# Start-up ordering of the Pool constant fills in a hand-synchronised cross-attention and FP6 FFN kernel

A Trainium2 kernel in raw Bass, reviewed for correctness before it was run.

## The reference

~~~python
import numpy as np
import jax
import jax.numpy as jnp
def _softmax(x, axis=-1):
    return jax.nn.softmax(x, axis=axis)
def _gelu(x):
    return jax.nn.gelu(x, approximate=True)
def _silu(x):
    return jax.nn.silu(x)
def _sigmoid(x):
    return jax.nn.sigmoid(x)
def _layernorm(x, axis=-1, eps=1e-05):
    m = jnp.mean(x, axis=axis, keepdims=True)
    v = jnp.var(x, axis=axis, keepdims=True)
    return (x - m) / jnp.sqrt(v + eps)
def _scatter_add(tgt, idx, src, axis=0):
    return tgt.at[idx].add(src)
def _segment_sum(src, seg, n):
    return jax.ops.segment_sum(src, seg, n)
kernel_name = 'mk_xattn_ffn_d1_seqx_r2_d97cf2'
def setup_inputs(seed: int=0):
    np.random.seed(seed)
    _w = jnp.asarray
    def _rec_inputs():
        import jax
        import jax.numpy as jnp
        _rk = jax.random.key(seed)
        x = -0.0005207 + 1.001 * jax.random.normal(jax.random.fold_in(_rk, 1), (8, 1024, 512), jnp.float32)
        _lenS = 1024 - jax.random.randint(jax.random.fold_in(_rk, 7), (8,), 0, max(1, 1024 // 4) + 1, jnp.int32)
        _lenS2 = 2048 - jax.random.randint(jax.random.fold_in(_rk, 8), (8,), 0, max(1, 2048 // 4) + 1, jnp.int32)
        _ctx_1024P = jax.random.normal(jax.random.fold_in(_rk, 11), (8, 16, 512), jnp.float32)
        _ctx_1024c = jax.random.dirichlet(jax.random.fold_in(_rk, 511), 0.3 * jnp.ones((16,), jnp.float32), (8, 2048))
        _ctx_1024t = jnp.einsum('bsk,bkd->bsd', _ctx_1024c, _ctx_1024P)
        _ctx_1024t = _ctx_1024t * jax.lax.rsqrt(jnp.mean(jnp.square(_ctx_1024t)) + 1e-12) * 0.953939
        ctx_1024 = 2.81802e-05 + 1.00001 * (_ctx_1024t + 0.3 * jax.random.normal(jax.random.fold_in(_rk, 611), (8, 2048, 512), jnp.float32))
        _validS = jnp.arange(1024)[None, :] < _lenS[:, None]
        _validS2 = jnp.arange(2048)[None, :] < _lenS2[:, None]
        _causal = jnp.tril(jnp.ones((1024, 1024), dtype=bool))
        mask_BxS2_bf1 = jnp.ones((8, 2048), dtype=bool)
        return (x, ctx_1024, mask_BxS2_bf1)
    x, ctx_1024, mask_BxS2_bf1 = _rec_inputs()
    def _L0_xattn_setup():
        import jax, jax.numpy as jnp
        import numpy as np
        EMB = 512
        HEADS = 16
        HEAD_DIM = EMB // HEADS
        EPS = 1e-05
        def _layer_norm(x, gamma, beta):
            m = jnp.mean(x, axis=-1, keepdims=True)
            v = jnp.mean(jnp.square(x - m), axis=-1, keepdims=True)
            return (x - m) / jnp.sqrt(v + EPS) * gamma + beta
        key = jax.random.key(seed)
        ks = jax.random.split(key, 8)
        B, Tx, Tc = (2, 512, 4096)
        scale = 1.0 / np.sqrt(EMB)
        return {'x': jax.random.normal(ks[0], (B, Tx, EMB), dtype=jnp.float32), 'context': jax.random.normal(ks[1], (B, Tc, EMB), dtype=jnp.float32), 'context_mask': jnp.ones((B, Tc), dtype=bool), 'Wq': jax.random.normal(ks[2], (EMB, EMB), dtype=jnp.float32) * scale, 'Wk': jax.random.normal(ks[3], (EMB, EMB), dtype=jnp.float32) * scale, 'Wv': jax.random.normal(ks[4], (EMB, EMB), dtype=jnp.float32) * scale, 'Wo': jax.random.normal(ks[5], (EMB, EMB), dtype=jnp.float32) * scale, 'bo': jnp.zeros((EMB,), dtype=jnp.float32), 'g1': jnp.ones((EMB,), dtype=jnp.float32), 'b1': jnp.zeros((EMB,), dtype=jnp.float32), 'g2': jnp.ones((EMB,), dtype=jnp.float32), 'b2': jnp.zeros((EMB,), dtype=jnp.float32)}
    _L0_xattn_all = _L0_xattn_setup()
    _L0_xattn_in = {k: v for k, v in _L0_xattn_all.items() if k in ('Wq', 'Wk', 'Wv', 'Wo', 'bo', 'g1', 'b1', 'g2', 'b2')}
    del _L0_xattn_all
    def _L0_ffn_setup():
        import jax, jax.numpy as jnp
        import numpy as np
        BLOCK_SIZE = 32
        FP6_E2M3_MAX = 7.5
        def _build_fp6_e2m3_grid():
            vals = set()
            for bits in range(64):
                s = bits >> 5 & 1
                e = bits >> 3 & 3
                m = bits & 7
                v = m / 8.0 if e == 0 else (1.0 + m / 8.0) * 2.0 ** (e - 1)
                vals.add(-v if s else v)
            return np.array(sorted(vals), dtype=np.float32)
        _GRID = jnp.asarray(_build_fp6_e2m3_grid())
        def _nearest_on_grid(x, grid):
            idx = jnp.clip(jnp.searchsorted(grid, x), 0, grid.shape[0] - 1)
            idx_lo = jnp.maximum(idx - 1, 0)
            v_hi = grid[idx]
            v_lo = grid[idx_lo]
            return jnp.where(jnp.abs(x - v_lo) <= jnp.abs(x - v_hi), v_lo, v_hi)
        def _mx_quantize(t, eps=1e-30):
            rows, K = t.shape
            blocks = t.reshape(rows, K // BLOCK_SIZE, BLOCK_SIZE)
            scales = jnp.maximum(jnp.max(jnp.abs(blocks), axis=-1) / FP6_E2M3_MAX, eps)
            q = _nearest_on_grid(blocks / scales[..., None], _GRID)
            return (q, scales)
        key = jax.random.key(seed)
        k1, k2, k3 = jax.random.split(key, 3)
        x = jax.random.normal(k1, (8, 4096, 512), dtype=jnp.float32)
        weight = jax.random.normal(k2, (512, 512), dtype=jnp.float32) * 0.02
        bias = jax.random.normal(k3, (512,), dtype=jnp.float32) * 0.02
        return {'x': x, 'weight': weight, 'bias': bias}
    _L0_ffn_all = _L0_ffn_setup()
    _L0_ffn_in = {k: v for k, v in _L0_ffn_all.items() if k in ('weight', 'bias')}
    del _L0_ffn_all
    return {'x': x, 'ctx_1024': ctx_1024, 'mask_BxS2_bf1': mask_BxS2_bf1, 'L0_xattn_Wq': _L0_xattn_in['Wq'], 'L0_xattn_Wk': _L0_xattn_in['Wk'], 'L0_xattn_Wv': _L0_xattn_in['Wv'], 'L0_xattn_Wo': _L0_xattn_in['Wo'], 'L0_xattn_bo': _L0_xattn_in['bo'], 'L0_xattn_g1': _L0_xattn_in['g1'], 'L0_xattn_b1': _L0_xattn_in['b1'], 'L0_xattn_g2': _L0_xattn_in['g2'], 'L0_xattn_b2': _L0_xattn_in['b2'], 'L0_ffn_weight': _L0_ffn_in['weight'], 'L0_ffn_bias': _L0_ffn_in['bias']}
def reference(x, ctx_1024, mask_BxS2_bf1, L0_xattn_Wq, L0_xattn_Wk, L0_xattn_Wv, L0_xattn_Wo, L0_xattn_bo, L0_xattn_g1, L0_xattn_b1, L0_xattn_g2, L0_xattn_b2, L0_ffn_weight, L0_ffn_bias):
    import jax
    import jax.numpy as jnp
    def _L0_xattn_ref(x, context, context_mask, Wq, Wk, Wv, Wo, bo, g1, b1, g2, b2):
        import jax, jax.numpy as jnp
        import numpy as np
        EMB = 512
        HEADS = 16
        HEAD_DIM = EMB // HEADS
        EPS = 1e-05
        def _layer_norm(x, gamma, beta):
            m = jnp.mean(x, axis=-1, keepdims=True)
            v = jnp.mean(jnp.square(x - m), axis=-1, keepdims=True)
            return (x - m) / jnp.sqrt(v + EPS) * gamma + beta
        B, Tx, C = x.shape
        Tc = context.shape[1]
        xn = _layer_norm(x, g1, b1)
        cn = _layer_norm(context, g2, b2)
        q = (xn @ Wq.T).reshape(B, Tx, HEADS, HEAD_DIM)
        k = (cn @ Wk.T).reshape(B, Tc, HEADS, HEAD_DIM)
        v = (cn @ Wv.T).reshape(B, Tc, HEADS, HEAD_DIM)
        scores = jnp.einsum('bqhs,bkhs->bhqk', q, k) / np.sqrt(HEAD_DIM)
        scores = jnp.where(context_mask[:, None, None, :], scores, -jnp.inf)
        attn = jax.nn.softmax(scores, axis=-1)
        out = jnp.einsum('bhqk,bkhs->bqhs', attn, v).reshape(B, Tx, C)
        return out @ Wo.T + bo
    def _L0_ffn_ref(x, weight, bias):
        import jax, jax.numpy as jnp
        import numpy as np
        BLOCK_SIZE = 32
        FP6_E2M3_MAX = 7.5
        def _build_fp6_e2m3_grid():
            vals = set()
            for bits in range(64):
                s = bits >> 5 & 1
                e = bits >> 3 & 3
                m = bits & 7
                v = m / 8.0 if e == 0 else (1.0 + m / 8.0) * 2.0 ** (e - 1)
                vals.add(-v if s else v)
            return np.array(sorted(vals), dtype=np.float32)
        _GRID = jnp.asarray(_build_fp6_e2m3_grid())
        def _nearest_on_grid(x, grid):
            idx = jnp.clip(jnp.searchsorted(grid, x), 0, grid.shape[0] - 1)
            idx_lo = jnp.maximum(idx - 1, 0)
            v_hi = grid[idx]
            v_lo = grid[idx_lo]
            return jnp.where(jnp.abs(x - v_lo) <= jnp.abs(x - v_hi), v_lo, v_hi)
        def _mx_quantize(t, eps=1e-30):
            rows, K = t.shape
            blocks = t.reshape(rows, K // BLOCK_SIZE, BLOCK_SIZE)
            scales = jnp.maximum(jnp.max(jnp.abs(blocks), axis=-1) / FP6_E2M3_MAX, eps)
            q = _nearest_on_grid(blocks / scales[..., None], _GRID)
            return (q, scales)
        batch_shape = x.shape[:-1]
        in_features = x.shape[-1]
        x2 = x.astype(jnp.float32).reshape(-1, in_features)
        w2 = weight.astype(jnp.float32)
        xq, xs = _mx_quantize(x2)
        wq, ws = _mx_quantize(w2)
        xd = (xq * xs[..., None]).reshape(x2.shape)
        wd = (wq * ws[..., None]).reshape(w2.shape)
        out = xd @ wd.T + bias
        return out.reshape(*batch_shape, -1)
    x = x + _L0_xattn_ref(_layernorm(x, axis=-1), ctx_1024, mask_BxS2_bf1, L0_xattn_Wq, L0_xattn_Wk, L0_xattn_Wv, L0_xattn_Wo, L0_xattn_bo, L0_xattn_g1, L0_xattn_b1, L0_xattn_g2, L0_xattn_b2)
    x = x + _L0_ffn_ref(_layernorm(x, axis=-1), L0_ffn_weight, L0_ffn_bias)
    return x
_drawn_inputs = setup_inputs
def setup_inputs(seed=0):
    import zlib
    import numpy as np
    out = dict(_drawn_inputs(seed))
    spreads = {'L0_xattn_bo': (0.0, 0.1),
     'L0_xattn_g1': (1.0, 0.2),
     'L0_xattn_b1': (0.0, 0.452),
     'L0_xattn_g2': (1.0, 0.2),
     'L0_xattn_b2': (0.0, 0.1)}
    factors = {'L0_ffn_bias': 3.546}
    for name, (base, spread) in spreads.items():
        noise = np.random.default_rng([zlib.crc32(name.encode()), seed]).standard_normal(out[name].shape)
        drawn = base * np.exp(spread * noise) if base else spread * noise
        out[name] = jnp.asarray(drawn.astype(out[name].dtype))
    for name, factor in factors.items():
        out[name] = (out[name] * factor).astype(out[name].dtype)
    return out
~~~

## The kernel before

This version failed with a data race:

~~~text
RaceCondition: Serialization hazard (Pool instruction with Q7 core 6 writing SBUF partitions 96-111 then Pool instruction with Q7 core 0 writing SBUF partitions 96-111): the earlier instruction is Pool instruction #10 and engine Pool is only synchronized with Pool instructions through #5 when the current instruction issues; two Q7 cores both reading, or both writing, the same 16 SBUF partitions at the same time can corrupt data and hang the Pool engine (seen on trn2 hardware). Make the Pool engine wait for the earlier instruction's completion before it issues the current one.
Earlier instruction:
I-349 :  PL Memset out=[dt.float32@minus_half_set:[[4, 128], [1, 4]]] mode=Const constant=3204448256  update:S[max_scores_reduced]+=2
Current instruction:
I-350 :  PL Memset out=[dt.float16@keys_stacked_set+3145728:[[32768, 2], [1, 32768]]] mode=Const constant=23552  update:S[constants_set]++1
~~~

~~~python
from contextlib import ExitStack, contextmanager
import concourse.bass as bass
from concourse import mybir
F32, F16, F8, U8 = mybir.dt.float32, mybir.dt.float16, mybir.dt.float8e4, mybir.dt.uint8
ALU, ACT, AX = mybir.AluOpType, mybir.ActivationFunctionType, mybir.AxisListType
P = 128
HALF = 512
EPS = 1e-5
MASK_K = MASK_Q = 60000.0
MAX_SCALE = 256.0
BLOCK = 32
FP6_MAX, SCALE_MIN = 7.5, 1e-30
FP8_STEP = 64.0
class Chain:
    def __init__(self, eng, sem):
        self.eng, self.sem, self.base, self.n = eng, sem, 0, 0
    def did(self, ins):
        ins.then_inc(self.sem, 1)
        self.n += 1
    def settle(self):
        self.eng.wait_ge(self.sem, self.base + self.n)
    @contextmanager
    def loop(self, count, per):
        with self.eng.Fori(0, count) as i:
            base, n = self.base, self.n
            self.base, self.n = base + n + i * per, 0
            yield i
            assert self.n == per, (self.n, per)
            self.base, self.n = base, n + count * per
def build(nc, x, ctx_in, mask, wqT, wkT, wvT, woT, bo, affine_in, w, wb, out):
    B, T, D = x.shape
    C = ctx_in.shape[1]
    H, HD = 16, D // 16
    CC = D // P
    G = H * HD // P
    J = P // HD
    assert (T, C, D, CC, G, J) == (1024, 2048, 512, 4, 4, 4)
    KT = C // P
    NU = 2 * G
    QT = HALF // P
    CCH, XCH = C // HALF, T // HALF
    NCH = CCH + XCH
    NB = D // BLOCK
    SCALE = float(HD) ** -0.5
    TT = T // P
    mask_dram = nc.dram_tensor("mask_rows", [B, C], F16, kind="Internal").ap()
    with ExitStack() as es:
        sb = lambda name, shape, dt: es.enter_context(nc.sbuf_tensor(name, shape, dt))
        sem = lambda name: es.enter_context(nc.semaphore(name))
        KA = sb("keys_stacked", [P, H * C], F16)
        QA = sb("queries_stacked", [P, NU * J * HALF], F16)
        V = sb("values", [P, KT * D], F32)
        WQ, WK, WV, WO, WD = (sb(f"w{n}T", [P, CC, D], F32) for n in "qkvod")
        R = sb("region", [P, 8192], F32)
        T4 = [R[:, 2048 * i:2048 * i + 2048].rearrange("p (c t) -> p c t", c=CC) for i in range(2)]
        X4 = R[:, 4096:6144].rearrange("p (n d) -> p n d", n=4)
        KS = R[:, 6144:8192].bitcast(F16).rearrange("p (s g t) -> p s g t", s=2, g=G)
        PR = [R[:, 2048 * i:2048 * i + 2048].rearrange("p (j t) -> p j t", j=J) for i in range(2)]
        AO = R[:, 4096:8192]
        AOg = AO.rearrange("p (g t) -> p g t", g=G)
        X1 = R[:, 0:4096].rearrange("p (i d) -> p i d", i=TT)
        XD = [V[:, D * i:D * i + D] for i in range(2)]
        XDT = [V[:, D * (2 + i):D * (3 + i)].rearrange("p (c t) -> p c t", c=CC) for i in range(2)]
        RL = sb("row_sums_inverse", [P, HALF], F32)
        Y8 = RL[:, 0:P].bitcast(F8)
        VR = [sb(f"v_tile{i}", [P, P], F32) for i in range(2)]
        bo_all, wb_all = V[:, 4 * D:5 * D], V[:, 5 * D:6 * D]
        ident = sb("ident", [P, P], F32)
        ones = sb("ones", [P, HD], F32)
        zeros = sb("zeros", [HD, P], F16)
        affine = sb("affine", [P, 4, CC], F32)
        stats = sb("stats", [P, 4, 6], F32)
        mv = sb("mean_var", [P, 4, 2], F32)
        ve = sb("var_eps", [P, 4], F32)
        rs = sb("rstd", [P, 4], F32)
        mhalf = sb("minus_half", [P, 4], F32)
        mpart = sb("max_parts", [P, 2, J * QT, 2], F32)
        nmax = sb("minus_max", [P, 2, J * QT], F32)
        mT = [sb(f"max_rows{i}", [J * QT, P], F16) for i in range(2)]
        amax, qscale, inv64, scale64 = (sb(n, [P, NB], F32) for n in ("amax", "qscale", "inv64", "scale64"))
        PS = es.enter_context(nc.psum_tensor("banks", [P, 8, HALF], F32))
        MXB = [PS[:, 0:2, :], PS[:, 2:4, :]]
        STB = [PS[:, 4, :], PS[:, 5, :]]
        OB, LB = PS[:, 6, :], PS[:, 7, :]
        block_of = lambda c: PS[:, c, :]
        s_w = sem("weights_loaded")
        s_id = sem("ident_steps")
        s_cst = sem("constants_set")
        s_msk = sem("mask_steps")
        s_mdr = sem("mask_rows_stored")
        s_mk = sem("mask_row_loaded")
        s_x = sem("tokens_loaded")
        s_ve = sem("variance_ready")
        s_rs = sem("rstd_ready")
        s_nx = sem("tokens_normalised")
        s_tp = sem("transposed")
        s_te = sem("transposed_copied")
        s_pj = sem("projected")
        s_k1 = sem("high_part_written")
        s_k2 = sem("low_part_written")
        s_vv = sem("values_written")
        s_kd = sem("stacked_rows_stored")
        s_mxf = sem("max_scores_made")
        s_mxd = sem("max_scores_reduced")
        s_nm = sem("maxima_ready")
        s_mt = sem("maxima_transposed")
        s_mc = sem("maxima_copied")
        s_mr = sem("maxima_row_stored")
        s_st = sem("scores_made")
        s_ex = sem("exponentials_made")
        s_pv = sem("pv_steps_done")
        s_vr = sem("v_tile_copied")
        s_on = sem("unit_normalised")
        s_xl = sem("residual_loaded")
        s_xb = sem("residual_biased")
        s_op = sem("out_projected")
        s_x1 = sem("x1_made")
        s_nz = sem("x1_normalised")
        s_fb = sem("x1_biased")
        s_xd = sem("quantised")
        s_tt = sem("quantised_transposed")
        s_tc = sem("quantised_copied")
        s_ff = sem("ffn_done")
        s_y = sem("y_made")
        s_out = sem("out_stored")
        s_dve = sem("vector_chain")
        blk = es.enter_context(nc.Block())
        @blk.sync
        def _(e):
            e.dma_start(R[0:B, 0:C // 4].bitcast(U8), mask).then_inc(s_w, 16)
            for n, (dst, src) in enumerate(((WK, wkT), (WV, wvT), (WQ, wqT), (WO, woT))):
                e.dma_start(dst[:, :, :], src.rearrange("(c p) n -> p c n", p=P)).then_inc(s_w, 16)
            e.dma_start(affine[:, :, :], affine_in).then_inc(s_w, 16)
            e.dma_start(X4, w.rearrange("(n p) c -> p n c", p=P)).then_inc(s_w, 16)
            e.wait_ge(s_msk, 2)
            e.dma_start(mask_dram, R[0:B, 1024:1024 + C // 2].bitcast(F16)).then_inc(s_mdr, 16)
            e.wait_ge(s_mdr, 16)
            e.wait_ge(s_cst, 2)
            e.wait_ge(s_tt, 4)
            with e.Fori(0, B) as b:
                xb = x[bass.ds(b, 1)].rearrange("a (c n p) d -> p (a c) n d", p=P, n=4)
                cb = ctx_in[bass.ds(b, 1)].rearrange("a (c n p) d -> p (a c) n d", p=P, n=4)
                def load(src, first=False):
                    e.dma_start(X4, src).then_inc(s_x, 16)
                def stack(c):
                    e.wait_ge(s_k2, (b * NCH + c + 1) * G)
                    parts = (0, 0, 1) if c < CCH else (0, 1, 0)
                    for i, part in enumerate(parts):
                        for j in range(J):
                            rows = slice(HD * i, HD * i + HD)
                            dst = KAv[rows, :, j, c * HALF:c * HALF + HALF] if c < CCH else QAv[rows, :, c - CCH, j, :]
                            e.dma_start(dst, KS[HD * j:HD * j + HD, part, :, :]).then_inc(s_kd, 16)
                KAv = KA[:, :].rearrange("p (g j t) -> p g j t", g=G, j=J)
                QAv = QA[:, :].rearrange("p (g q j t) -> p g q j t", g=G, q=2, j=J)
                e.dma_start(KA[3 * HD:3 * HD + 1, :].rearrange("p (h t) -> p h t", h=H),
                            mask_dram[bass.ds(b, 1), :].rearrange("b (o t) -> b o t", o=1)
                            .broadcast_to([1, H, C])).then_inc(s_mk, 16)
                load(cb[:, 0])
                for c in range(NCH):
                    if c + 1 < NCH:
                        e.wait_ge(s_tp, b * (CC * NCH) + CC * (c + 1))
                        load(cb[:, c + 1] if c + 1 < CCH else xb[:, c + 1 - CCH])
                    stack(c)
                with e.Fori(0, NU // 2) as g:
                    for q in range(2):
                        e.wait_ge(s_mc, b * NU + 2 * g + q + 1)
                        e.dma_start(QA[3 * HD + 1:3 * HD + 2, bass.ds((2 * g + q) * J * HALF, J * HALF)]
                                    .rearrange("o (r p) -> o r p", p=P), mT[q][:, :]).then_inc(s_mr, 16)
                e.wait_ge(s_pv, b * (NU * KT) + NU * KT + 2)
                for row, src in ((bo_all, bo), (wb_all, wb)):
                    e.dma_start(row, src.rearrange("(a n) -> a n", a=1).broadcast_to([P, D])).then_inc(s_xl, 16)
                for h in range(2):
                    e.dma_start(X1[:, 4 * h:4 * h + 4, :], xb[:, h]).then_inc(s_xl, 16)
                ob = out[bass.ds(b, 1)].rearrange("a (i p) d -> p (a i) d", p=P)
                for i in range(TT):
                    e.wait_ge(s_y, b * TT + i + 1)
                    e.dma_start(ob[:, i, :], X1[:, i, :]).then_inc(s_out, 16)
                e.wait_ge(s_out, b * (16 * TT) + 16 * TT)
        @blk.gpsimd
        def _(e):
            e.memset(ident[:, :], 0.0).then_inc(s_id, 1)
            e.wait_ge(s_id, 1)
            e.affine_select(out=ident[:, :], in_=ident[:, :], compare_op=ALU.not_equal, fill=1.0, base=0,
                            pattern=[[-1, P]], channel_multiplier=1).then_inc(s_id, 1)
            e.memset(ones[:, :], 1.0).then_inc(s_pv, 2)
            e.memset(zeros[:, :], 0.0).then_inc(s_ex, 2)
            e.memset(mhalf[:, :], -0.5).then_inc(s_mxd, 2)
            e.memset(KA[3 * HD:3 * HD + 2, :], MAX_SCALE).then_inc(s_cst, 1)
            e.memset(QA[3 * HD:3 * HD + 2, :], MASK_Q).then_inc(s_cst, 1)
            e.wait_ge(s_w, 16 * 7)
            e.tensor_copy(R[0:B, 2048:2048 + C], R[0:B, 0:C // 4].bitcast(U8)).then_inc(s_msk, 1)
            e.wait_ge(s_msk, 1)
            e.tensor_scalar(R[0:B, 1024:1024 + C // 2].bitcast(F16), R[0:B, 2048:2048 + C], MASK_K, -MASK_K,
                            ALU.mult, ALU.add).then_inc(s_msk, 1)
            def rstd(count, n=4):
                e.wait_ge(s_ve, count)
                e.tensor_tensor(rs[:, 0:n], ve[:, 0:n], mhalf[:, 0:n], ALU.pow).then_inc(s_rs, 1)
            per = CCH + 2 * XCH + TT
            with e.Fori(0, B) as b:
                with e.Fori(0, CCH + 2 * XCH) as c:
                    rstd(b * per + c + 1)
                e.wait_ge(s_vv, b * KT + KT)
                with e.Fori(0, G) as g:
                    for q in range(2):
                        with e.Fori(0, KT // 2) as k:
                            for u in range(2):
                                s = b * (NU * KT) + (2 * g + q) * KT + 2 * k + u
                                e.wait_ge(s_pv, s + 1)
                                e.tensor_copy(VR[u][:, :], V[:, bass.ds((2 * k + u) * D + g * P, P)]).then_inc(s_vr, 1)
                e.wait_ge(s_xl, b * 64 + 64)
                for i in range(TT + 1):
                    if i < TT:
                        e.tensor_tensor(X1[:, i, :], X1[:, i, :], bo_all, ALU.add).then_inc(s_xb, 1)
                        rstd(b * per + CCH + 2 * XCH + i + 1, 1)
                    if i > 0:
                        e.wait_ge(s_nz, b * TT + i)
                        e.tensor_tensor(X1[:, i - 1, :], X1[:, i - 1, :], wb_all, ALU.add).then_inc(s_fb, 1)
        @blk.vector
        def _(e):
            ch = Chain(e, s_dve)
            def norm_stats(tiles, n, count):
                for i, t in enumerate(tiles):
                    ch.did(e.bn_stats(stats[:, i, :], t))
                ch.settle()
                for i in range(n):
                    ch.did(e.bn_aggr(mv[:, i, :], stats[:, i, :]))
                ch.settle()
                e.tensor_scalar(ve[:, 0:n], mv[:, 0:n, 1], EPS, None, ALU.add).then_inc(s_ve, 1)
                e.wait_ge(s_rs, count)
            def centre(dst, src, i):
                return e.tensor_scalar(dst, src, mv[:, i, 0:1], rs[:, i:i + 1], ALU.subtract, ALU.mult)
            def fp6(t):
                tb = t.rearrange("p (k e) -> p k e", e=BLOCK)
                yb = Y8.rearrange("p (k e) -> p k e", e=BLOCK)
                ch.did(e.tensor_reduce(amax[:, :], tb, AX.X, ALU.max, apply_absolute_value=True))
                ch.settle()
                ch.did(e.tensor_scalar(qscale[:, :], amax[:, :], 1.0 / FP6_MAX, SCALE_MIN, ALU.mult, ALU.max))
                ch.settle()
                ch.did(e.reciprocal(inv64[:, :], qscale[:, :]))
                ch.did(e.tensor_scalar(scale64[:, :], qscale[:, :], FP8_STEP, None, ALU.mult))
                ch.settle()
                ch.did(e.tensor_scalar(inv64[:, :], inv64[:, :], 1.0 / FP8_STEP, None, ALU.mult))
                ch.settle()
                ch.did(e.tensor_tensor(yb, tb, inv64[:, :].rearrange("p (k o) -> p k o", o=1)
                                       .broadcast_to([P, NB, BLOCK]), ALU.mult, saturate=False))
                ch.settle()
                return e.tensor_tensor(tb, yb, scale64[:, :].rearrange("p (k o) -> p k o", o=1)
                                       .broadcast_to([P, NB, BLOCK]), ALU.mult)
            e.wait_ge(s_w, 16 * 7)
            for n in range(4):
                fp6(X4[:, n, :]).then_inc(s_xd, 1)
            per_norm, per_unit, per_tile = 8, 2, 8
            per_batch = CCH * per_norm + XCH * (2 * per_norm + 4) + NU * per_unit + TT * per_tile
            calls = CCH + 2 * XCH + TT
            with ch.loop(B, per_batch) as b:
                def norm(c, twice):
                    tiles = [X4[:, i, :] for i in range(4)]
                    e.wait_ge(s_x, b * (16 * NCH) + 16 * c + 16)
                    k = c if not twice else CCH + 2 * (c - CCH)
                    norm_stats(tiles, 4, b * calls + k + 1)
                    if twice:
                        for i in range(4):
                            ch.did(centre(tiles[i], tiles[i], i))
                        ch.settle()
                        norm_stats(tiles, 4, b * calls + k + 2)
                    for i in range(4):
                        last = centre(tiles[i], tiles[i], i)
                    last.then_inc(s_nx, 1)
                def low_parts(c):
                    for i in range(G):
                        e.wait_ge(s_k1, b * (NCH * G) + G * c + i + 1)
                        e.tensor_tensor(KS[:, 1, i, :], block_of(2 + i), KS[:, 0, i, :],
                                        ALU.subtract).then_inc(s_k2, 1)
                norm(0, False)
                for c in range(NCH):
                    if c + 1 < NCH:
                        norm(c + 1, c + 1 >= CCH)
                    low_parts(c)
                NH = 2 * J * QT * NU
                def max_rows(idx, buf, rows):
                    for r in rows:
                        for h in range(2):
                            e.wait_ge(s_mxf, b * NH + idx + 1)
                            e.tensor_reduce(mpart[:, buf, bass.ds(r, 1), h],
                                            MXB[h], AX.XY, ALU.max).then_inc(s_mxd, 1)
                            idx = idx + 1
                def maxima(buf, n):
                    e.wait_ge(s_mxd, b * NH + first_idx(n) + 2)
                    ch.did(e.tensor_reduce(nmax[:, buf, :], mpart[:, buf, :, :], AX.X, ALU.max, negate=True))
                    ch.settle()
                    e.tensor_scalar(nmax[:, buf, :], nmax[:, buf, :], 1.0 / MAX_SCALE, None, ALU.mult).then_inc(s_nm, 1)
                    e.wait_ge(s_mt, b * NU + n + 1)
                    e.wait_ge(s_mr, 16 * (b * NU + n))
                    e.tensor_copy(mT[buf][:, :], PS[0:J * QT, 3, 0:P]).then_inc(s_mc, 1)
                def first_idx(n):
                    if isinstance(n, int) and n == 0:
                        return 32
                    return 40 + 32 * (n - 1) + 24
                def unit(g, q, last):
                    n = 2 * g + q
                    idx = 40 + 32 * n
                    if not (last and q == 1):
                        with e.Fori(0, J - 1) as k:
                            max_rows(idx + 8 * k, 1 - q, [k * QT + t for t in range(QT)])
                        maxima(1 - q, n + 1)
                        if not last:
                            max_rows(idx + 24, q, [(J - 1) * QT + t for t in range(QT)])
                    e.wait_ge(s_pv, b * (NU * KT) + n * KT + KT + 2)
                    ch.did(e.reciprocal(RL[:, :], LB))
                    ch.settle()
                    e.tensor_tensor(AO[:, bass.ds(n * HALF, HALF)], OB, RL[:, :], ALU.mult).then_inc(s_on, 1)
                max_rows(0, 0, range(J * QT))
                maxima(0, 0)
                max_rows(32, 1, [(J - 1) * QT + t for t in range(QT)])
                with ch.loop(G - 1, 4) as g:
                    unit(g, 0, False)
                    unit(g, 1, False)
                unit(G - 1, 0, True)
                unit(G - 1, 1, True)
                def x1_tile(i):
                    e.wait_ge(s_op, b * TT + i + 1)
                    e.wait_ge(s_xb, b * TT + i + 1)
                    e.tensor_tensor(X1[:, i, :], block_of(i % 2), X1[:, i, :], ALU.add).then_inc(s_x1, 1)
                    e.wait_ge(s_x1, b * TT + i + 1)
                    norm_stats([X1[:, i, :]], 1, b * calls + CCH + 2 * XCH + i + 1)
                    if i >= 2:
                        e.wait_ge(s_tt, 4 + b * TT + i - 1)
                    centre(XD[i % 2], X1[:, i, :], 0).then_inc(s_nz, 1)
                    e.wait_ge(s_nz, b * TT + i + 1)
                    fp6(XD[i % 2]).then_inc(s_xd, 1)
                def y_tile(i):
                    e.wait_ge(s_ff, b * TT + i + 1)
                    e.wait_ge(s_fb, b * TT + i + 1)
                    e.tensor_tensor(X1[:, i, :], block_of(4 + i % 2), X1[:, i, :], ALU.add).then_inc(s_y, 1)
                x1_tile(0)
                for i in range(1, TT):
                    x1_tile(i)
                    y_tile(i - 1)
                y_tile(TT - 1)
        @blk.scalar
        def _(e):
            for n in range(4):
                e.wait_ge(s_tt, n + 1)
                e.activation(WD[:, :, n * P:n * P + P], PS[:, n % 2, :].rearrange("p (c t) -> p c t", c=CC),
                             ACT.Copy).then_inc(s_tc, 1)
            with e.Fori(0, B) as b:
                def turned(c, buf, x_side):
                    for cc in range(CC):
                        e.wait_ge(s_tp, 16 * 1 + b * (4 * NCH) + 4 * c + cc + 1)
                        e.activation(T4[buf][:, cc, :], block_of(cc % 2), ACT.Identity,
                                     bias=affine[:, 2 * x_side + 1, cc:cc + 1],
                                     scale=affine[:, 2 * x_side, cc:cc + 1]).then_inc(s_te, 1)
                def high_parts(c, base):
                    e.wait_ge(s_kd, (b * NCH + c) * (16 * 3 * J))
                    for i in range(G):
                        e.wait_ge(s_pj, b * (8 * CCH + 4 * XCH) + base + i + 1)
                        e.activation(KS[:, 0, i, :], block_of(2 + i), ACT.Copy).then_inc(s_k1, 1)
                def values(c, base):
                    for i in range(4):
                        e.wait_ge(s_pj, b * (8 * CCH + 4 * XCH) + base + 4 + i + 1)
                        e.activation(V[:, bass.ds((4 * c + i) * D, D)], block_of(2 + i), ACT.Copy).then_inc(s_vv, 1)
                turned(0, 0, 0)
                for c in range(NCH):
                    base = 8 * min(c, CCH) + 4 * max(c - CCH, 0)
                    high_parts(c, base)
                    if c + 1 < NCH:
                        turned(c + 1, (c + 1) % 2, int(c + 1 >= CCH))
                    if c < CCH:
                        values(c, base)
                with e.Fori(0, NU * KT // 4) as k:
                    for u in range(4):
                        s = b * (NU * KT) + 4 * k + u
                        e.wait_ge(s_pv, s + 1)
                        for j in range(J):
                            e.wait_ge(s_st, J * s + j + 1)
                            e.activation(PR[u % 2][:, j, :], STB[j % 2], ACT.Exp, scale=SCALE).then_inc(s_ex, 1)
                for i in range(TT):
                    e.wait_ge(s_tt, 4 + b * TT + i + 1)
                    if i >= 2:
                        e.wait_ge(s_ff, b * TT + i - 1)
                    e.activation(XDT[i % 2], block_of(2 + i % 2).rearrange("p (c t) -> p c t", c=CC),
                                 ACT.Copy).then_inc(s_tc, 1)
        @blk.tensor
        def _(e):
            def turn(dst, src):
                for i in range(4):
                    mm = e.transpose(dst[:, i * P:i * P + P], src(i), ident[:, :])
                return mm
            e.wait_ge(s_id, 2)
            for n in range(4):
                e.wait_ge(s_xd, n + 1)
                if n >= 2:
                    e.wait_ge(s_tc, n - 1)
                turn(block_of(n % 2), lambda c: X4[:, n, c * P:c * P + P]).then_inc(s_tt, 1)
            e.wait_ge(s_cst, 2)
            e.wait_ge(s_w, 16 * 7)
            with e.Fori(0, B) as b:
                def turn_chunk(c):
                    e.wait_ge(s_nx, b * NCH + c + 1)
                    for cc in range(CC):
                        k = CC * c + cc
                        if k >= 2:
                            e.wait_ge(s_te, b * (CC * NCH) + k - 1)
                        turn(block_of(cc % 2), lambda i: X4[:, i, cc * P:cc * P + P]).then_inc(s_tp, 1)
                def contract(bank, lhs, rhs):
                    for cc in range(CC):
                        mm = e.matmul(bank, lhs(cc), rhs(cc), start=(cc == 0), stop=(cc == CC - 1))
                    return mm
                turn_chunk(0)
                for c in range(NCH):
                    tok = T4[c % 2]
                    W = WK if c < CCH else WQ
                    e.wait_ge(s_te, b * (CC * NCH) + CC * (c + 1))
                    for i in range(G):
                        if 0 < c <= CCH:
                            e.wait_ge(s_vv, b * KT + 4 * (c - 1) + i + 1)
                        elif c > CCH:
                            e.wait_ge(s_k2, (b * NCH + c - 1) * G + i + 1)
                        contract(block_of(2 + i), lambda cc: W[:, cc, i * P:i * P + P],
                                 lambda cc: tok[:, cc, :]).then_inc(s_pj, 1)
                    if c + 1 < NCH:
                        turn_chunk(c + 1)
                    if c < CCH:
                        for i in range(4):
                            e.wait_ge(s_k2, (b * NCH + c) * G + i + 1)
                            contract(block_of(2 + i), lambda cc: tok[:, cc, i * P:i * P + P],
                                     lambda cc: WV[:, cc, :]).then_inc(s_pj, 1)
                NH = 2 * J * QT * NU
                MXR, STR = 3 * HD + 1, 3 * HD + 2
                def max_row(idx, g, q, j, t):
                    n = 2 * g + q
                    for h in range(2):
                        e.wait_ge(s_mxd, b * NH + idx + h + 1)
                        for k in range(2):
                            mm = e.matmul(MXB[h][:, k, :], QA[0:MXR, bass.ds((n * J + j) * HALF + t * P, P)],
                                          KA[0:MXR, bass.ds((g * J + j) * C + (2 * h + k) * HALF, HALF)],
                                          start=True, stop=True)
                        mm.then_inc(s_mxf, 1)
                def turn_maxima(n, buf):
                    e.wait_ge(s_nm, b * NU + n + 1)
                    e.matmul(PS[0:J * QT, 3, 0:P], nmax[:, buf, :], ident[:, :], start=True, stop=True).then_inc(s_mt, 1)
                def scores(g, q, kt):
                    n = 2 * g + q
                    s = b * (NU * KT) + n * KT + kt
                    for j in range(J):
                        e.wait_ge(s_ex, J * s + j + 1)
                        e.matmul(STB[j % 2], KA[0:STR, bass.ds((g * J + j) * C + kt * P, P)],
                                 QA[0:STR, bass.ds((n * J + j) * HALF, HALF)], start=True, stop=True).then_inc(s_st, 1)
                def weigh(g, q, kt, buf, end):
                    s = b * (NU * KT) + (2 * g + q) * KT + kt
                    e.wait_ge(s_ex, J * s + J + 2)
                    e.wait_ge(s_vr, s + 1)
                    for j in range(J):
                        e.matmul(OB[HD * j:HD * j + HD, :], VR[buf][:, HD * j:HD * j + HD], PR[buf][:, j, :],
                                 start=False, stop=end, skip_group_check=True)
                    for j in range(J):
                        mm = e.matmul(LB[HD * j:HD * j + HD, :], ones[:, :], PR[buf][:, j, :],
                                      start=False, stop=end, skip_group_check=True)
                    mm.then_inc(s_pv, 1)
                def unit(g, q, last):
                    n = 2 * g + q
                    idx = 40 + 32 * n
                    more = not (last and q == 1)
                    e.wait_ge(s_mr, 16 * (b * NU + n) + 16)
                    scores(g, q, 0)
                    e.wait_ge(s_on, b * NU + n)
                    for bank in (OB, LB):
                        e.matmul(bank[:, 0:2], zeros[:, :], zeros[:, 0:2], start=True, stop=False,
                                 skip_group_check=True)
                    ng, nq = (g, 1) if q == 0 else (g + 1, 0)
                    with e.Fori(0, J - 1) as k:
                        for u in range(4):
                            scores(g, q, 4 * k + u + 1)
                            if more:
                                max_row(idx + 8 * k + 2 * u, ng, nq, k, u)
                            weigh(g, q, 4 * k + u, u % 2, False)
                    scores(g, q, KT - 3)
                    weigh(g, q, KT - 4, 0, False)
                    if more:
                        turn_maxima(n + 1, 1 - q)
                    for u in (1, 2, 3):
                        if u < 3:
                            scores(g, q, KT - 3 + u)
                        if not last:
                            for t in ((0,), (1,), (2, 3))[u - 1]:
                                if t == 0:
                                    e.wait_ge(s_mc, b * NU + n + 2)
                                max_row(idx + 24 + 2 * t, g + 1, q, J - 1, t)
                        weigh(g, q, KT - 4 + u, u % 2, u == 3)
                e.wait_ge(s_kd, (b * NCH + NCH) * (16 * 3 * J))
                e.wait_ge(s_mk, b * 16 + 16)
                e.wait_ge(s_vv, b * KT + KT)
                for j in range(J):
                    for t in range(QT):
                        max_row(8 * j + 2 * t, 0, 0, j, t)
                turn_maxima(0, 0)
                e.wait_ge(s_mc, b * NU + 1)
                for t in range(QT):
                    max_row(32 + 2 * t, 0, 1, J - 1, t)
                with e.Fori(0, G - 1) as g:
                    unit(g, 0, False)
                    unit(g, 1, False)
                unit(G - 1, 0, True)
                unit(G - 1, 1, True)
                e.wait_ge(s_on, b * NU + NU)
                for i in range(TT + 1):
                    if i < TT:
                        if i >= 2:
                            e.wait_ge(s_x1, b * TT + i - 1)
                        contract(block_of(i % 2), lambda cc: AOg[:, cc, i * P:i * P + P],
                                 lambda cc: WO[:, cc, :]).then_inc(s_op, 1)
                    if i > 0:
                        k = i - 1
                        e.wait_ge(s_xd, 4 + b * TT + k + 1)
                        if k >= 2:
                            e.wait_ge(s_tc, 4 + b * TT + k - 1)
                        turn(block_of(2 + k % 2), lambda c: XD[k % 2][:, c * P:c * P + P]).then_inc(s_tt, 1)
                        e.wait_ge(s_tc, 4 + b * TT + k + 1)
                        if k >= 2:
                            e.wait_ge(s_y, b * TT + k - 1)
                        contract(block_of(4 + k % 2), lambda cc: XDT[k % 2][:, cc, :],
                                 lambda cc: WD[:, cc, :]).then_inc(s_ff, 1)
def kernel(x, ctx_1024, mask_BxS2_bf1, L0_xattn_Wq, L0_xattn_Wk, L0_xattn_Wv, L0_xattn_Wo, L0_xattn_bo,
           L0_xattn_g1, L0_xattn_b1, L0_xattn_g2, L0_xattn_b2, L0_ffn_weight, L0_ffn_bias):
    import numpy as np
    import concourse.bacc as bacc
    from concourse.bass_utils import run_bass_kernel_spmd
    lay = np.ascontiguousarray
    ins = {
        "x": lay(x), "context": lay(ctx_1024), "mask": lay(mask_BxS2_bf1).view(np.uint8),
        "wqT": lay(np.transpose(L0_xattn_Wq)), "wkT": lay(np.transpose(L0_xattn_Wk)),
        "wvT": lay(np.transpose(L0_xattn_Wv)), "woT": lay(np.transpose(L0_xattn_Wo)), "bo": lay(L0_xattn_bo),
        "affine": lay(np.stack([np.asarray(a).reshape(-1, P).T for a in
                                (L0_xattn_g2, L0_xattn_b2, L0_xattn_g1, L0_xattn_b1)], axis=1)),
        "w": lay(L0_ffn_weight), "wb": lay(L0_ffn_bias),
    }
    nc = bacc.Bacc("TRN2", target_bir_lowering=False, num_devices=1)
    aps = [nc.dram_tensor(f"in_{k}", a.shape, mybir.dt.from_np(a.dtype), kind="ExternalInput").ap()
           for k, a in ins.items()]
    y = nc.dram_tensor("out", ins["x"].shape, F32, kind="ExternalOutput").ap()
    build(nc, *aps, y)
    r = run_bass_kernel_spmd(nc, [{f"in_{k}": a for k, a in ins.items()}], core_ids=[0])
    return r.results[0]["out"]
~~~

## The change

The kernel runs layer norm, cross-attention with split fp16 keys and queries, and an FP6-quantised FFN, with every engine ordered by explicit semaphores. The change makes Pool wait for the `mhalf` fill before it fills rows 96 and 97 of the stacked keys, and wait for that fill before it fills the same rows of the stacked queries. Both waits reuse semaphores that the fills already increment. Two Q7 cores then never write partitions 96-111 at the same time.

~~~diff
--- before.py
+++ after.py
@@ -184,9 +184,11 @@
                             pattern=[[-1, P]], channel_multiplier=1).then_inc(s_id, 1)
             e.memset(ones[:, :], 1.0).then_inc(s_pv, 2)
             e.memset(zeros[:, :], 0.0).then_inc(s_ex, 2)
             e.memset(mhalf[:, :], -0.5).then_inc(s_mxd, 2)
+            e.wait_ge(s_mxd, 2)
             e.memset(KA[3 * HD:3 * HD + 2, :], MAX_SCALE).then_inc(s_cst, 1)
+            e.wait_ge(s_cst, 1)
             e.memset(QA[3 * HD:3 * HD + 2, :], MASK_Q).then_inc(s_cst, 1)
             e.wait_ge(s_w, 16 * 7)
             e.tensor_copy(R[0:B, 2048:2048 + C], R[0:B, 0:C // 4].bitcast(U8)).then_inc(s_msk, 1)
             e.wait_ge(s_msk, 1)
~~~

## The check

The check is the build for the chip, then a run in the instruction-level simulator with its race detector on. The run must end, and the outputs must be finite and agree with the reference within bounds. The ways it can end:

A. it passes
B. a data race: two accesses to the same memory (SBUF, PSUM or DRAM) that nothing orders, a PSUM bank conflict among them
C. a semaphore race: a wait that different increments can meet, or an increment or clear that is not ordered with a wait and can change what the wait sees
D. deadlock or hang: instructions wait on each other for ever, whether the build finds the cycle, the simulator stops, or the run times out
E. NaN or inf turns up in an output or on the way
F. wrong values: finite, but they differ from the reference by more than the check allows
G. a read of memory that was never written or still holds another tile's data, or an access out of bounds
H. the build refuses the kernel: no space, an operand or instruction that the hardware rules do not allow, or a check of the builder such as low-precision accumulation
I. the chip stops the program with an error

## The review, before the run

**The change.** `e.wait_ge(s_mxd, 2)` is met only by the `mhalf` fill's single `+2`. Vector's increments of `s_mxd` come after Tensor's `s_cst >= 2`, which is after this wait. Each Q7 core works in order, so the older `ident` and `ones` writes are covered too.

`s_cst >= 1` can only be the KA fill. The QA fill is covered by `e.wait_ge(s_msk, 1)` on a later Pool instruction before the first 128-partition `rstd`. The reported hazard is closed and nothing there can hang.

**Start-up, checked safe.**
- `s_w`: seven DMAs give 112, which every wait on `s_w` asks for in full.
- `mask_dram`: the store is waited on through `s_mdr` before the broadcast load.
- `X4`: chunk 0 is loaded only after `s_tt >= 4`, when the weight transposes have read it.
- `fp6`: 6 chain steps, each dependent step settled. Dividing by 64 puts the FP6 grid on e4m3 values.
- Vector chain: 72 + 16 + 64 = 152 per batch, which matches `per_batch`.

**Attention counts, checked safe.**
- `s_mxd`, `s_ex` and `s_pv` start at 2 as credits for two buffers, and their waits match.
- The row-maximum events are 32 + 8 + 6·32 + 24 = 256 = `NH`.

**PSUM banks 0 and 1 between the weight transposes and the first chunk.** This place deserves the least trust. The four weight transposes alternate banks 0, 1, 0, 1. Scalar copies each out with `PS[:, n % 2, :]` and increments `s_tc`.

Tensor waits `if n >= 2: e.wait_ge(s_tc, n - 1)`, so its last such wait is `s_tc >= 2`. That covers only the copies of n = 0 and n = 1. It then waits for `s_cst`, `s_w` and `s_nx`, and `turn_chunk(0)` writes `block_of(0)` and `block_of(1)`. The guard there is `if k >= 2: e.wait_ge(s_te, ...)`, so k = 0 and k = 1 have none.

No indirect path helps:
- `s_nx` comes from Vector, which waited on `s_x`, `s_rs` and its own chain.
- `s_x` comes from Sync's DMA, issued after `s_tt >= 4`. That says the transposes are finished, not that the copies are.
- `s_rs` comes from Pool, which at that point has waited on nothing from Scalar.

The Scalar reads for n = 2 (bank 0) and n = 3 (bank 1) are therefore unordered with the new PE writes. Even if the wait at n = 3 is credited with a third increment already posted, the n = 3 copy cannot be covered, because its transpose comes after that wait. The DMA and the norm make a real overlap unlikely, but the detector's message counts synchronised instructions, not elapsed time. The Trainium skill's PSUM page also asks for a semaphore guard per bank and quadrant. A wait for `s_tc >= 4` before the loop is missing.

**The wait in `turned`.** Scalar waits `e.wait_ge(s_tp, 16 * 1 + b * (4 * NCH) + 4 * c + cc + 1)`, which is 17 for the first quarter. The only increments of `s_tp` are in `turn_chunk`, one per quarter. The weight transposes use `s_tt`, and Sync's own wait on `s_tp` has no offset of 16.

Tensor issues k = 0 and k = 1, so `s_tp` is 2, then waits for `s_te >= 1`. Scalar posts that only after seeing 17. Sync stops at `s_tp >= 4`, Vector at `s_x >= 32`, and Pool at its second `s_ve`. This is a certain deadlock in batch 0, chunk 0, so the kernel cannot pass.

**Which comes first.** The unordered transposes k = 0 and k = 1 must issue before Tensor reaches the wait that never ends. A detector that checks at issue stops there. Deadlock is the first symptom only if that bank reuse goes unreported.

Chances: A 1%, B 62%, C 2%, D 32%, E 0.5%, F 0.5%, G 1%, H 0.5%, I 0.5%.

Forecast: B.

## The result

The version failed with a data race.

~~~text
PsumBankConflict: PSUM bank conflict (core 0): PE WRITE(banks) and the earlier Activation READ(banks) both use PSUM bank 0, partitions 0-31, and nothing orders them: the earlier instruction is Activation instruction #3 and engine PE is only synchronized with Activation instructions through #2. Two engines may not access one 2048-byte PSUM bank within the same 32-partition quadrant at the same time, reads included and whether or not their bytes overlap (here partitions 0-127 on Activation and 0-127 on PE): the bank is one single-ported RAM per partition and the hardware does not arbitrate. On trn2 the NEFF runs to completion and NRT reports TRAINIUM_NC_ERROR_TYPE_PSUM_COLLISION (NRT_EXEC_COMPLETED_WITH_ERR, code 1004), a colliding read can return corrupted data and a colliding Activation or DVE write is mostly dropped; measured for every pairing of a PE write, an Activation read or write and a DVE read or write in one block, clean across quadrants and across banks. Order the two with a semaphore wait, or put them on different banks. (neuron-cc's scheduler fences such pairs, in a pass concourse does not run; Tile serializes the accesses to each PSUM bank.)
Prior Instruction I-2148 : ACT Activation wait:S[quantised_transposed]>=3 out=[dt.float32@wdT_set+256:[[2048, 128], [512, 4], [1, 128]]] in=[dt.float32@banks_set:[[4096, 128], [1, 512]], 0, 1, 0] func=ActivationFunctionType.Copy  update:S[quantised_copied]++1
Current Instruction I-2630 :  PE Matmult wait:S[tokens_normalised]>=R[PE_tmp_2627] out=[dt.float32@banks_set:[[4096, 128], [1, 128]]] in=[dt.float32@ident_set:[[128, 128], [1, 128]], dt.float32@region_set+4096:[[8192, 128], [1, 128]]] start_tensor_calc=True stop_tensor_calc=True is_transpose=True tile_size=(128, 128) tile_position=(0, 0) 
~~~

## The repair

A later version passed the same check. Against the failing version:

~~~diff
--- before.py
+++ after.py
@@ -348,7 +348,7 @@
             with e.Fori(0, B) as b:
                 def turned(c, buf, x_side):
                     for cc in range(CC):
-                        e.wait_ge(s_tp, 16 * 1 + b * (4 * NCH) + 4 * c + cc + 1)
+                        e.wait_ge(s_tp, b * (CC * NCH) + CC * c + cc + 1)
                         e.activation(T4[buf][:, cc, :], block_of(cc % 2), ACT.Identity,
                                      bias=affine[:, 2 * x_side + 1, cc:cc + 1],
                                      scale=affine[:, 2 * x_side, cc:cc + 1]).then_inc(s_te, 1)
@@ -394,6 +394,7 @@
                 if n >= 2:
                     e.wait_ge(s_tc, n - 1)
                 turn(block_of(n % 2), lambda c: X4[:, n, c * P:c * P + P]).then_inc(s_tt, 1)
+            e.wait_ge(s_tc, 4)
             e.wait_ge(s_cst, 2)
             e.wait_ge(s_w, 16 * 7)
             with e.Fori(0, B) as b:
~~~

## Which parts matter

Each of these was run through the same check:

- only the part of the repair at lines 351 to 351 (from `e.wait_ge(s_tp, 16 * 1 + b * (4 * NCH) + 4 * c + cc + 1)`) of the failing version: failed with a data race, as before
- only the part of the repair at lines 397 to 397 (from `e.wait_ge(s_cst, 2)`) of the failing version: deadlocked ("DeadlockException: Deadlock detected! / simulate(): machine quiescent with 19 timeline(s) still parked — deadlock: /   core 0 I-2161: parked on SemWait { wait: SyncWait { sync_type: semaphore, id: 110, ant_name: Some("transposed"), wait_mode: sem_ge_reg, wait_value: None, wait_reg: Some("Activation_tmp_2158") }, receive_overhead_ns: 8 }")

## Why

**The fault.** PSUM banks 0 and 1 pass from the weight transposes to the first token chunk with no full handover.

In the start-up loop, Tensor writes transpose n into `block_of(n % 2)`, so the banks go 0, 1, 0, 1. Scalar copies each one out with `PS[:, n % 2, :]` and increments `s_tc`. Tensor's only wait for those copies there is `if n >= 2: e.wait_ge(s_tc, n - 1)`. At n = 2 it waits for 1 and at n = 3 for 2, so it leaves the loop knowing only that the copies of n = 0 and n = 1 are finished.

It then waits for `s_cst`, `s_w` and, in `turn_chunk(0)`, `s_nx`. None of these carries a Scalar completion beyond those two:
- `s_nx` comes from Vector, behind `s_x`, `s_rs` and Vector's own chain.
- `s_x` comes from a DMA that Sync issues after `s_tt >= 4`, which says the transposes are done, not the copies.
- `s_rs` comes from Pool, which at that point has waited on nothing from Scalar.

The guard in `turn_chunk` is `if k >= 2`, so quarters k = 0 and k = 1 have no `s_te` wait.

**How the message arises.** The earlier instruction waits for `S[quantised_transposed]>=3` and writes `wdT_set+256`. That is the n = 2 copy (n·P = 256), the third Activation instruction, which reads bank 0. The current one is a PE transpose of `region_set+4096`, the start of `X4`, into the start of the banks, behind a wait on `tokens_normalised`. That is the first transpose of k = 0 in batch 0, chunk 0. "Only synchronized with Activation instructions through #2" is exactly the `s_tc >= 2` of n = 3. The n = 3 copy against k = 1 on bank 1 is open in the same way, but the run stopped before it.

**The repair.** The added `e.wait_ge(s_tc, 4)` stands before the batch loop and needs all four copies. Nothing else increments `s_tc` before the FFN stage, so 4 can only mean those copies. This orders both banks, and it is a cure, not a silencing.

The run with only this line confirms that it removes the race: the result becomes a deadlock. The run with only the other line still fails with the race.

**The second fault.** The change at line 351 removes a separate fault that the race hid. `s_tp` rises by one per quarter from zero, yet `turned` waited for `16 * 1 + ...`, which is 17 the first time.

In code order, Tensor posts k = 0 and k = 1, then waits for `s_te >= 1` before k = 2. Scalar would post that `s_te` only after its wait for 17 is met. Tensor therefore waits for Scalar, and Scalar for quarters that Tensor has not issued. The tool's parked wait on `transposed`, held in an Activation register, fits this.

Dropping the 16 is the whole effect of line 351: `CC` is asserted to be 4, so `CC * NCH` and `CC * c` equal the old terms. Both lines are needed to pass.

**The Pool waits.** The two Pool waits of the change have no part in this failure. The failing instruction stands after Tensor's `s_cst >= 2`, so both Pool fills had completed. The version that passes keeps both waits. Whether each is needed on its own was not run.

## On a chip

The PSUM page of the Trainium skill says a TensorE write and a ScalarE read of one bank and quadrant at the same time raise `PSUM_COLLISION` and can give the reader wrong data, which here would damage `WD`. Nothing shown says the two would overlap in time, since a DMA load and a norm lie between them. By the code, this version would hang on a chip in any case at the `s_tp` wait for 17.

## The review in hindsight

The review was right about the letter and the place. The deciding step was to carry a number out of the start-up loop: "its last such wait is `s_tc >= 2`. That covers only the copies of n = 0 and n = 1." It then closed the indirect paths through `s_nx`, `s_x` and `s_rs`, and noted that `s_tt >= 4` speaks for the transposes, not for the copies out of the bank. The tool's "through #2" is the same count.

It also found the wait for 17 in `turned` and settled the order by code position: the unordered transposes issue before Tensor reaches the `s_te` wait that never ends. The run with only the `s_tc` wait added confirmed that deadlock as the next failure. No real flaw shows in the steps that led to the forecast.

## What to carry to other kernels

When a loop hands two buffers back and forth with a wait that lags by two, its last two readers are still open when the loop ends. Before the next phase reuses those PSUM banks, count the last wait against the number of readers, and if no other wait on the way carries their completion, add a final wait for all of them. The increment of the engine that filled the bank does not show that the bank has been read. When a change clears an early failure, go on through the code that the old version never reached: here a race and a deadlock stood one behind the other.
